# A change to a kernel

A Trainium2 kernel in raw Bass. Each change is traced through the code before it is run; then its result is given, and at the end why.

## The inputs

The reference program's inputs, by name, type and shape:

~~~text
L0_attn_a_x: float32 [4, 512, 128]
L0_attn_a_W: float32 [400, 128]
L0_attn_b_Wi: float32 [128, 128]
L0_attn_b_Wf: float32 [128, 128]
L0_attn_b_Wg: float32 [128, 128]
L0_attn_b_conv_i: float32 [128, 4]
L0_attn_b_conv_f: float32 [128, 4]
L0_attn_b_g_norm_weight: float32 [128]
L0_attn_b_Wo: float32 [128, 128]
L0_ffn_gate_w: float32 [8, 128]
L0_ffn_expert_bias: float32 [8]
L0_ffn_w1: float32 [8, 128, 352]
L0_ffn_w2: float32 [8, 352, 128]
L0_ffn_w3: float32 [8, 128, 352]
~~~

## The kernel

This version passes the check below. Parts that the changes do not touch are left out, as marked.

~~~python
from contextlib import ExitStack
import concourse.bass as bass
from concourse import mybir
F32 = mybir.dt.float32
BF16 = mybir.dt.bfloat16
I32 = mybir.dt.int32
U32 = mybir.dt.uint32
ALU = mybir.AluOpType
ACT = mybir.ActivationFunctionType
AX = mybir.AxisListType
ADD, SUB, MUL = ALU.add, ALU.subtract, ALU.mult
P = 128
B, T, C = 4, 512, 128
NT = B * T // P
TB = T // P
H, HS = 16, 8
VW = HS + 1
GH = 4
NG = H // GH
GROUPS = B * NG
NE, HID = 8, 352
HC = [(0, 128), (128, 128), (256, 96)]
HP = P * len(HC)
TOPK = 2
HT = NT // 2
JOBS = 24
LN_EPS = 1e-5
LOG_EPS = 1e-7
CONV_K = 4
# ... lines 30 to 33 left out
UNITS = 10
# ... lines 35 to 39 left out
PLAN = unit_plan()
# ... lines 41 to 47 left out
def build(nc, x, W, Wi, Wf, Wg, conv_i, conv_f, gnw, Wo, gate_w, ebias, w1, w2, w3, out):
# ... lines 49 to 54 left out
    with ExitStack() as ctx:
        def sb(name, shape, dt=F32):
            return ctx.enter_context(nc.sbuf_tensor(name, shape, dt))
        def sem(name):
            return ctx.enter_context(nc.semaphore(name))
        ps = ctx.enter_context(nc.psum_tensor("ps", [P, 8, 512], F32))
# ... lines 61 to 63 left out
        ones = sb("ones", [P, P])
        trib = sb("trib", [P, P], BF16)
        onesb = sb("onesb", [P, P], BF16)
# ... lines 67 to 72 left out
        mhalf = sb("mhalf", [P, HT])
        ebt = sb("ebt", [P, NE])
        WT = sb("WT", [P, 3 * C + H])
        gwT = sb("gwT", [P, NE])
        xt = sb("xt", [P, NT, C])
        xh = sb("xh", [P, NT, C])
        xT = sb("xT", [P, NT * P])
# ... lines 80 to 91 left out
        s_dve = sem("s_dve")
# ... lines 93 to 98 left out
        s_xT = sem("s_xT")
        s_out = sem("s_out")
        count = {"dve": 0, "act": 0, "pool": 0}
        def link(ins, sems={"dve": s_dve, "act": s_act, "pool": s_pool}, engs={"dve": nc.vector, "act": nc.scalar, "pool": nc.gpsimd}, who="dve"):
            count[who] += 1
            ins.then_inc(sems[who], 1)
            engs[who].wait_ge(sems[who], count[who])
        def bc(ap, shape):
            return ap.to_broadcast(shape)
        def norm_stats(n, hf):
            v = nc.vector
            t = range(HT * hf, HT * hf + HT)
            for i in t:
                ins = v.bn_stats(st6[:, i, :], xt[:, i, :])
            link(ins)
            for i in t:
                ins = v.bn_aggr(mv[:, i, :], st6[:, i, :])
            ins.then_inc(s_var, 1)
        def norm_root(n, hf):
            g = nc.gpsimd
            t = slice(HT * hf, HT * hf + HT)
            g.wait_ge(s_var, 2 * n + hf + 1)
            link(g.tensor_scalar(lnv[:, t], mv[:, t, 1], LN_EPS, None, ADD), who="pool")
            g.tensor_tensor(lnr[:, t], lnv[:, t], mhalf[:, :], ALU.pow).then_inc(s_std, 1)
        def norm_apply(n, hf):
            v = nc.vector
            if n:
                v.wait_ge(s_xTp, 4 * n - 2 + 2 * hf)
            v.wait_ge(s_std, 2 * n + hf + 1)
            for i in range(HT * hf, HT * hf + HT):
                v.tensor_scalar(xh[:, i, :], xt[:, i, :], mv[:, i, 0:1], lnr[:, i:i + 1], SUB, MUL).then_inc(s_norm, 1)
        def turn_tensor(n, c, bank):
            pe = nc.tensor
            pe.wait_ge(s_norm, NT * n + 4 * c + 4)
            for k in range(4):
                i = 4 * c + k
                ins = pe.transpose(ps[:, bank, P * k:P * k + P], xh[:, i, :], ident[:, :])
            ins.then_inc(s_xTp, 1)
        def turn_scalar(n, c, bank):
            a = nc.scalar
            a.wait_ge(s_xTp, 4 * n + c + 1)
            a.activation(xT[:, 512 * c:512 * c + 512], ps[:, bank, :], ACT.Copy).then_inc(s_xT, 1)
# ... lines 141 to 153 left out
        first = sb("first", [P, NE])
# ... lines 155 to 157 left out
        slots = sb("slots", [P, 2, TOPK, HT], U32)
        jobf = sb("jobf", [P, JOBS])
        job_expert = sb("job_expert", [P, 2, JOBS], I32)
# ... lines 161 to 194 left out
        OT = asb("OT", [P, 7, P])
# ... lines 196 to 233 left out
        s_Y = sem("s_Y")
        s_xa = sem("s_xa")
        BK_S, BK_D, BK_OFF, BK_DIA, BK_T = 0, 3, 5, 6, 7
# ... lines 237 to 334 left out
        def proj_tensor(b):
# ... lines 336 to 349 left out
            for t in range(TB):
                i = TB * b + t
                ins = pe.matmul(ps[:, 4 + t // 2, 256 * (t % 2):256 * (t % 2) + C + H], xT[:, P * i:P * i + P],
                                WT[:, 2 * C:3 * C + H], start=True, stop=True)
            ins.then_inc(s_vzp, 1)
        def gates_tensor(hf):
# ... lines 356 to 360 left out
            for o, m in ((0, tri), (HT * H, ones)):
                ins = pe.matmul(ps[:, 6, o:o + HT * H], m[:, :], lg[:, HT * hf:HT * hf + HT, :].rearrange("p t h -> p (t h)"),
# ... lines 363 to 365 left out
            for b in range(2 * hf, 2 * hf + 2):
# ... lines 367 to 370 left out
                for i in range(TB):
                    ins = pe.transpose(ps[0:H, 7, P * i:P * i + P], Gt[:, b, i, :], ident[:, :])
# ... lines 373 to 498 left out
        LAG = 4
        LAST = UNITS * (GROUPS + 2) + LAG + 4
        def at(U, offset, stage, width=1):
# ... lines 502 to 504 left out
        def scores_tensor(G, u):
# ... lines 506 to 520 left out
            if kind == "diag":
                for j in range(TB):
                    ins = block(P * j, P, r, j, P * j)
            elif kind == "far":
                block(0, 384, r, 0, P)
                ins = block(384, P, r, 2, 3 * P)
            else:
                block(0, 256, r, 1, 2 * P)
                ins = block(256, 256, r + 1, 1, 2 * P)
            ins.then_inc(s_S, 1)
# ... lines 531 to 541 left out
        def sums_tensor(G, n):
# ... lines 543 to 545 left out
            if n == 0:
                pe.wait_ge(s_vp, len(PAIR) * (b + 1))
                pe.wait_ge(s_Q, UNITS * (G + 1))
                if G:
                    pe.wait_ge(s_Oo, G)
            if n == NOFF:
                pe.wait_ge(s_PD, GH * (G + 1))
# ... lines 553 to 555 left out
            for r in range(GH):
                u, col = block_at(r, i, j)
                ins = pe.matmul(ps[32 * r:32 * r + VW, bank, P * i:P * i + P], vp[:, b % 2, n, GH * g + r, :],
                                PP[:, G % 2, u, col:col + P], start=(n in (0, NOFF)), stop=False, skip_group_check=True)
            ins.then_inc(s_pv, 1)
        def turn_sums_tensor(G, part2):
            pe = nc.tensor
            if part2:
                pe.wait_ge(s_Y, 2 * G + 1)
                pe.wait_ge(s_Od, G + 1)
            else:
                pe.wait_ge(s_Oo, G + 1)
                if G:
                    pe.wait_ge(s_Y, 2 * G)
            for k in range(4) if part2 else range(3):
                ins = pe.transpose(ps[:, BK_T, P * k:P * k + P], OT[:, (3 if part2 else 0) + k, :], ident[:, :])
            ins.then_inc(s_OT, 1)
        def heads_tensor():
            pe = nc.tensor
            pe.wait_ge(s_gT, B)
            pe.wait_ge(s_vz, 2 * B)
# ... lines 577 to 579 left out
            for U in range(LAST):
                if U < UNITS * GROUPS:
                    scores_tensor(*divmod(U, UNITS))
# ... lines 583 to 589 stand in the diff
            for k in (BK_OFF, BK_DIA):
                v.memset(ps[:, k, :], 0.0).then_inc(s_zb, 1)
            for U in range(LAST):
                if U < UNITS * GROUPS:
# ... lines 594 to 598 left out
                at(U, 2 * UNITS + LAG - 4, lambda G, n: take_sums_vector(G, False))
                at(U, 2 * UNITS + LAG, lambda G, n: take_sums_vector(G, True))
                at(U, 2 * UNITS + LAG - 1, lambda G, n: combine_vector(G, False))
                at(U, 2 * UNITS + LAG + 3, lambda G, n: combine_vector(G, True))
# ... lines 603 to 609 stand in the diff
            v.wait_ge(s_OT, 2 * G + 1 + part2)
            turned = ps[:, BK_T, :].rearrange("p (k r c) -> p k r c", r=GH, c=32)[:, :, :, 0:VW]
            hs = slice(GH * g, GH * g + GH)
            if not part2:
                v.tensor_tensor(tmp[:], turned[:, 0:3], bc(rowf[:, b, 1:TB, hs].unsqueeze(3), [P, 3, GH, VW]), MUL).then_inc(s_Y, 1)
                return
            v.wait_ge(s_Y, 2 * G + 1)
            link(v.tensor_copy(YS[:, 0, hs, :], turned[:, 0]))
            v.tensor_tensor(YS[:, 1:TB, hs, :], turned[:, 1:4], tmp[:], ADD).then_inc(s_Y, 1)
            v.wait_ge(s_Y, 2 * G + 2)
            if g == NG - 1:
# ... lines 621 to 623 left out
                v.tensor_tensor(xb, xb, YS[:, :, :, 0:HS], ADD).then_inc(s_xa, 1)
                v.wait_ge(s_xa, b + 1)
        def square_scalar(G, u):
# ... lines 627 to 630 left out
            if G >= 2 and u == 0:
                a.wait_ge(s_pv, UNITS * (G - 1))
            a.activation(PP[:, G % 2, u, :], A[:, U % 4, :], ACT.Square, bias=feps[:, b:b + 1]).then_inc(s_Q, 1)
# ... lines 634 to 640 left out
        def take_sums_vector(G, diagonal):
            v = nc.vector
            v.wait_ge(s_pv, UNITS * G + (UNITS if diagonal else NOFF))
# ... lines 644 to 649 left out
        def heads_scalar():
            a = nc.scalar
            a.wait_ge(s_fs, 2)
            for G in range(GROUPS):
                for u in range(UNITS):
# ... lines 655 to 661 stand in the diff
                for r in range(GH):
                    u = PLAN.index(("diag", r))
                    hh = GH * G + r
                    g.wait_ge(s_E, hh + 1)
# ... lines 666 to 672 stand in the diff
        rows = sb("rows", [P, 4, C])
        rowsT = sb("rowsT", [P, 2, P])
        silu = sb("silu", [P, 2, HP])
        hid = sb("hid", [P, 2, HP])
        ysb = sb("ysb", [P, 4, C])
# ... lines 678 to 680 left out
        s_rd = sem("s_rd")
        s_re = sem("s_re")
        s_M = sem("s_M")
        s_rank = sem("s_rank")
        s_slot = sem("s_slot")
        s_job = sem("s_job")
        s_rk = sem("s_rk")
        s_scat = [sem("s_scat0"), sem("s_scat1")]
        s_row = [sem(f"s_row{k}") for k in range(4)]
        s_rTp = sem("s_rTp")
        s_rT = sem("s_rT")
        s_AB = sem("s_AB")
# ... lines 693 to 696 left out
        s_yp = sem("s_yp")
        s_y = sem("s_y")
        s_yst = [sem(f"s_yst{k}") for k in range(4)]
        s_gat = [sem(f"s_gat{k}") for k in range(B)]
        s_xm = sem("s_xm")
        PJ = JOBS // 4
        def weights_sync():
            sp = nc.sync
            sp.wait_ge(s_part, PARTS * B)
            sp.wait_ge(s_gpart, GPARTS * B)
            sp.dma_start(w13[:, :, 0, 0:HID], w1.rearrange("e c h -> c e h")).then_inc(s_ww, 16)
            sp.dma_start(w13[:, :, 1, 0:HID], w3.rearrange("e c h -> c e h")).then_inc(s_ww, 16)
# ... lines 709 to 757 stand in the diff
            def e8(ap):
# ... lines 759 to 784 stand in the diff
                link(v.tensor_tensor(Q8[:], Q8[:], iom(), MUL))
                link(v.tensor_reduce(m2[:, :], Q8[:], AX.X, ALU.min))
                link(v.tensor_tensor(oh[:, k], iom(), e8(m2[:, :]), ALU.is_equal))
                if k == 0:
                    link(v.scalar_tensor_tensor(V8[:], oh[:, 0], NEG, V8[:], MUL, ADD))
                else:
# ... lines 791 to 800 stand in the diff
                link(v.tensor_tensor_scan(cumE[:].rearrange("p e t -> p (e t)"), carry1[:].rearrange("p e t -> p (e t)"),
                                          totE[:].rearrange("p e t -> p (e t)"), 0.0, MUL, ADD))
                link(v.tensor_tensor(cmp16[:], bc(cumE[:, :, HT - 1:HT], [P, NE, HT]), bc(io128[:, :].unsqueeze(1), [P, NE, HT]), ALU.is_gt))
                link(v.tensor_reduce(tiles[:, :], cmp16[:], AX.X, ADD))
                link(v.tensor_tensor_scan(ends[:, :], ones[:, 0:NE], tiles[:, :], 0.0, MUL, ADD))
                link(v.tensor_tensor(first[:, :], ends[:, :], tiles[:, :], SUB))
                link(v.tensor_scalar(first[:, :], first[:, :], float(P), None, MUL))
# ... lines 808 to 814 stand in the diff
                if m >= 2:
                    v.wait_ge(s_xm, m - 1)
                link(v.tensor_copy(slots[:, hf], slotf[:]))
                link(v.tensor_tensor(cmpj[:], bc(iojob[:, :].unsqueeze(2), [P, JOBS, NE]), bc(ends[:, :].unsqueeze(1), [P, JOBS, NE]), ALU.is_ge))
# ... lines 819 to 825 stand in the diff
            g = nc.gpsimd
# ... lines 827 to 841 stand in the diff
                g.wait_ge(s_slot, TOPK * (m + 1))
                g.wait_ge(s_job, m + 1)
                g.wait_ge(s_zero, 32)
            g.indirect_dma_start(xr[hf], bass.IndirectOffsetOnAxis(ap=slots[:, hf, k, i:i + 1], axis=0),
                                 xs[k][:, HT * hf + i, :], None).then_inc(s_scat[hf], 16)
        def gather_pool(m):
            g, hf = nc.gpsimd, m % 2
            for k in range(4):
                g.wait_ge(s_yst[k], 16 * PJ * (m + 1))
            for i in range(HT):
                for k in range(TOPK):
                    g.indirect_dma_start(xs[k][:, HT * hf + i, :], None, yr[hf],
                                         bass.IndirectOffsetOnAxis(ap=slots[:, hf, k, i:i + 1], axis=0)).then_inc(s_gat[2 * hf + i // TB], 16)
        def add_vector(m):
            v, hf = nc.vector, m % 2
            for b in range(2 * hf, 2 * hf + 2):
                t = slice(TB * b, TB * b + TB)
                v.wait_ge(s_gat[b], 16 * TOPK * TB * (m // 2 + 1))
                link(v.tensor_tensor(xh[:, t, :], xs[0][:, t, :], xh[:, t, :], ADD))
                ins = v.tensor_tensor(xt[:, t, :], xt[:, t, :], xh[:, t, :], ADD)
            ins.then_inc(s_xm, 1)
            v.wait_ge(s_xm, m + 1)
        def looped(eng, step, lo, hi, last):
            for s in range(4 * lo):
                step(s // 4, s % 4, s)
            with eng.Fori(lo, hi) as q:
                for k in range(4):
                    step(q, k, None)
            for s in range(4 * hi, last + 1):
                step(s // 4, s % 4, s)
        def before(q, k, d):
            return (q - (d - k + 3) // 4, (k - d) % 4)
        def after(q, k):
            return (q, k + 1) if k < 3 else (q + 1, 0)
        def jobs_sync(m):
            sp = nc.sync
            hf = m % 2
            sp.wait_ge(s_scat[hf], 16 * TOPK * HT * (m // 2 + 1))
            def load(q, k):
                sp.wait_ge(s_rTp, JOBS * m + 4 * q + k - 3)
                sp.dma_start(rows[:, k, :], xr[hf][bass.ds((4 * q + k) * P, P), :]).then_inc(s_row[k], 16)
            def store(q, k):
                sp.wait_ge(s_y, JOBS * m + 4 * q + k + 1)
                sp.dma_start(yr[hf][bass.ds((4 * q + k) * P, P), :], ysb[:, k, :]).then_inc(s_yst[k], 16)
            def step(q, k, s):
                if s is None or s < JOBS:
                    if s is None or m or s >= 4:
                        load(q, k)
                    else:
                        sp.dma_start(rows[:, k, :], xr[hf][P * k:P * k + P, :]).then_inc(s_row[k], 16)
                if s is None or s >= 5:
                    store(*before(q, k, 5))
            looped(sp, step, 2, PJ, JOBS + 4)
        def jobs_tensor(m):
            pe = nc.tensor
            hf = m % 2
            pe.wait_ge(s_job, m + 1)
            if m == 0:
                pe.wait_ge(s_ww, 16 * 5)
            def turn(q, k):
                J = JOBS * m + 4 * q + k
                pe.wait_ge(s_row[k], 16 * (PJ * m + q + 1))
                if m or not isinstance(J, int) or J >= 2:
                    pe.wait_ge(s_rT, J - 1)
                pe.transpose(ps[:, 5 + k % 2, 0:P], rows[:, k, :], ident[:, :]).then_inc(s_rTp, 1)
            def up(q, k):
                J = JOBS * m + 4 * q + k
                pe.wait_ge(s_wj, J + 1)
                pe.wait_ge(s_rT, J + 1)
                if m or not isinstance(J, int) or J >= 2:
                    pe.wait_ge(s_hid, J - 1)
                for w in range(2):
                    for c in range(len(HC)):
                        ins = pe.matmul(ps[:, 2 * (k % 2) + w, P * c:P * c + P],
                                        wj[:, k % 2, w, P * c:P * c + P], rowsT[:, k % 2, :],
                                        start=True, stop=True)
                    ins.then_inc(s_AB, 1)
            def down(q, k):
                e = pe.value_load(job_expert[0:1, hf, bass.ds(4 * q + k, 1)], min_val=0, max_val=NE - 1)
                J = JOBS * m + 4 * q + k
                pe.wait_ge(s_hid, J + 1)
                if m or not isinstance(J, int) or J >= 1:
                    pe.wait_ge(s_y, J)
                for c, (h0, hw) in enumerate(HC):
                    ins = pe.matmul(ps[:, 7, 0:P], hid[0:hw, k % 2, P * c:P * c + P], w2s[0:hw, bass.ds(e, 1), c, :].squeeze(1),
# ... lines 927 to 932 stand in the diff
                    up(q, k)
# ... lines 934 to 958 stand in the diff
                if m or not isinstance(J, int) or J >= 2:
                    v.wait_ge(s_AB, 2 * (J - 1))
                v.tensor_copy(wj[:, k % 2, :, :].rearrange("p w h -> p (w h)"),
                              w13[:, bass.ds(e, 1), :, :].rearrange("p e w h -> p (e w h)")).then_inc(s_wj, 1)
            def mix(q, k):
                J = JOBS * m + 4 * q + k
                v.wait_ge(s_silu, J + 1)
                v.wait_ge(s_AB, 2 * J + 2)
# ... lines 967 to 1010 stand in the diff
        s_gg = sem("s_gg")
        s_osq = sem("s_osq")
        s_og = sem("s_og")
        s_ho = sem("s_ho")
        s_osb = sem("s_osb")
        s_ms = sem("s_ms")
        s_rt = sem("s_rt")
# ... lines 1018 to 1143 stand in the diff
            proj_sync()
            fill_sync()
            sp.wait_ge(s_fill, 64)
# ... lines 1147 to 1151 left out
            sp.wait_ge(s_xa, B)
# ... lines 1153 to 1155 left out
            for hf in range(2):
                sp.wait_ge(s_xm, hf + 3)
                sp.dma_start(out_rows[:, HT * hf:HT * hf + HT, :], xt[:, HT * hf:HT * hf + HT, :]).then_inc(s_out, 16)
            sp.wait_ge(s_out, 32)
        @block.gpsimd
        def _(g):
# ... lines 1162 to 1173 stand in the diff
        def _(a):
            for hf in range(2):
                proj_scalar(2 * hf)
                proj_scalar(2 * hf + 1)
# ... lines 1178 to 1191 stand in the diff
            for hf in range(2):
                proj_tensor(2 * hf)
# ... lines 1194 to 1207 stand in the diff
            for hf in range(2):
                norm_stats(0, hf)
                norm_apply(0, hf)
            for hf in range(2):
# ... lines 1212 to 1217 left out
                gate_rows_vector(2 * hf)
                if hf == 0:
                    for k in range(5, 10):
# ... lines 1221 to 1234 stand in the diff
        'L0_attn_b_conv_f', 'L0_attn_b_g_norm_weight', 'L0_attn_b_Wo', 'L0_ffn_gate_w', 'L0_ffn_expert_bias',
        'L0_ffn_w1', 'L0_ffn_w2', 'L0_ffn_w3']
def kernel(**inputs):
# ... lines 1238 to 1251 left out
~~~

## The check

Each version is built for the chip and then run in the instruction-level simulator with its race detector on. The run must end, and the outputs must be finite and agree with the reference within bounds. A version can fail by a data race, a semaphore race, a deadlock, NaN or inf, wrong values, a read of memory that it has not written, or a refusal by the build. The simulator fills memory that was never written with NaN and refuses most reads of bytes that still belong to an earlier tile.

## Change 1, to the kernel above

~~~diff
--- before.py
+++ after.py
@@ -583,7 +583,7 @@
                 at(U, UNITS + LAG, lambda G, n: sums_tensor(G, n), UNITS)
                 at(U, 2 * UNITS + LAG - 2, lambda G, n: turn_sums_tensor(G, False))
                 at(U, 2 * UNITS + LAG + 2, lambda G, n: turn_sums_tensor(G, True))
-                prepare_tensor(0, U)
+                prepare_heads_tensor(U)
         def heads_vector():
             v = nc.vector
             v.wait_ge(s_vz, 2 * B)
@@ -603,7 +603,8 @@
                 b, k = divmod(U - 1, UNITS * NG)
                 if b + 1 < B and k % 2 == 0 and k < 20:
                     parts_vector(b + 1, k // 2)
-                prepare_vector(0, U)
+                for stage in stages_at(IN_HEADS, U):
+                    prepare_vector(0, stage)
         def combine_vector(G, part2):
             v = nc.vector
             b, g = divmod(G, NG)
@@ -655,7 +656,8 @@
                     if PLAN[u][0] == "diag":
                         gate_scalar(G, PLAN[u][1])
                     square_scalar(G, u)
-                    prepare_scalar(0, UNITS * G + u)
+                    for stage in stages_at(IN_HEADS, UNITS * G + u):
+                        prepare_scalar(0, stage)
         def heads_pool():
             g = nc.gpsimd
             for G in range(GROUPS):
@@ -666,7 +668,7 @@
                     g.wait_ge(s_Q, UNITS * G + u + 1)
                     w = PP[:, G % 2, u, :]
                     g.tensor_tensor(w, w, E[:, hh % 4, :], MUL).then_inc(s_PD, 1)
-                    prepare_pool(0, UNITS * G + u)
+                    prepare_heads_pool(UNITS * G + u)
                 if G % NG == 1 and G // NG + 1 < B:
                     decayed_pool(G // NG + 1)
         att.close()
@@ -709,49 +711,56 @@
             sp.wait_ge(s_store, STORES * B)
             for k, (h0, hw) in enumerate(HC):
                 sp.dma_start(w2s[0:hw, :, k, :], w2[:, h0:h0 + hw, :].rearrange("e p c -> p e c")).then_inc(s_ww, 16)
-        PREP_STATS, PREP_APPLY, PREP_TURN, PREP_LOGITS = 98, 103, 109, 129
-        PREP_SOFTMAX, PREP_EXP, PREP_TOP, PREP_RANKS, PREP_SLOTS, PREP_SCALE = 130, 131, 133, 139, 140, 144
-        def turned_free(m):
-            if m == 0:
-                return lambda U: nc.tensor.wait_ge(s_Y, 2 * ((U - 2 * UNITS - LAG - 3) // UNITS + 1))
-            return lambda U: None
-        def prepare_tensor(m, U=None):
+        IN_HEADS = {"stats": 98, "apply": 103, "turn0": 109, "turn1": 119, "logits": 129, "softmax": 130, "exp": 131,
+                    "top": 133, "first": 134, "second": 136, "ranks": 139, "slots": 140, "experts": 142, "scale": 144}
+        IN_JOBS = {"stats": 0, "apply": 1, "turn0": 3, "turn1": 4, "logits": 5, "softmax": 5, "exp": 6, "top": 7,
+                   "first": 7, "second": 8, "ranks": 9, "slots": 10, "experts": 11, "scale": 11}
+        LO = 3
+        def prep_bank(m):
+            return ps[:, BK_T if m == 0 else 4, :]
+        def prepare_tensor(m, stage, U=None):
             pe = nc.tensor
             n, hf = 1 + 2 * (m // 2), m % 2
-            for k in range(2):
-                if U in (None, PREP_TURN + 10 * k):
-                    turned_free(m)(U)
-                    if U is None and k:
-                        pe.wait_ge(s_xT, 4 * n + 2 * hf + k)
-                    turn_tensor(n, 2 * hf + k, BK_T)
-            if U in (None, PREP_LOGITS):
-                turned_free(m)(U)
-                pe.wait_ge(s_xT, 4 * n + 2 * hf + 2)
+            first_turn = 4 * n + 2 * hf
+            if m == 0 and stage in ("turn0", "turn1", "logits", "ranks"):
+                pe.wait_ge(s_Y, 2 * ((U - 2 * UNITS - LAG - 3) // UNITS + 1))
+            if stage == "turn0":
+                if m:
+                    pe.wait_ge(s_rk, m)
+                turn_tensor(n, 2 * hf, BK_T if m == 0 else 4)
+            if stage == "turn1":
+                pe.wait_ge(s_xT, first_turn + 1)
+                turn_tensor(n, 2 * hf + 1, BK_T if m == 0 else 4)
+            if stage == "logits":
+                pe.wait_ge(s_xT, first_turn + 2)
                 for i in range(HT):
                     ii = HT * hf + i
-                    ins = pe.matmul(ps[:, BK_T, NE * i:NE * i + NE], xT[:, P * ii:P * ii + P], gwT[:, :], start=True, stop=True)
+                    ins = pe.matmul(prep_bank(m)[:, NE * i:NE * i + NE], xT[:, P * ii:P * ii + P], gwT[:, :], start=True, stop=True)
                 ins.then_inc(s_lgp, 1)
-            if U in (None, PREP_RANKS):
-                turned_free(m)(U)
+            if stage == "ranks":
                 pe.wait_ge(s_M, m + 1)
                 pe.wait_ge(s_const, NCONST)
                 flat = chosen[:].rearrange("p t e -> p (t e)")
-                pe.matmul(ps[:, BK_T, 0:64], trib[:, :], flat, start=True, stop=True)
-                pe.matmul(ps[:, BK_T, 64:128], onesb[:, :], flat, start=True, stop=True).then_inc(s_rank, 1)
-            for at_, s_, c in ((PREP_TURN + 2, s_xT, 4 * n + 2 * hf + 1), (PREP_TURN + 12, s_xT, 4 * n + 2 * hf + 2),
-                               (PREP_LOGITS + 2, s_rd, m + 1), (PREP_RANKS + 2, s_rk, m + 1)):
-                if U == at_:
-                    pe.wait_ge(s_, c)
-        def prepare_scalar(m, U=None):
+                pe.matmul(prep_bank(m)[:, 0:64], trib[:, :], flat, start=True, stop=True)
+                pe.matmul(prep_bank(m)[:, 64:128], onesb[:, :], flat, start=True, stop=True).then_inc(s_rank, 1)
+        def prepare_heads_tensor(U):
+            for stage, place in IN_HEADS.items():
+                if U == place:
+                    prepare_tensor(0, stage, U)
+            for stage, sem_, c in (("turn0", s_xT, 5), ("turn1", s_xT, 6), ("logits", s_rd, 1), ("ranks", s_rk, 1)):
+                if U == IN_HEADS[stage] + 2:
+                    nc.tensor.wait_ge(sem_, c)
+        def prepare_scalar(m, stage):
             a = nc.scalar
             n, hf = 1 + 2 * (m // 2), m % 2
-            for k in range(2):
-                if U in (None, PREP_TURN + 10 * k):
-                    turn_scalar(n, 2 * hf + k, BK_T)
-            if U in (None, PREP_EXP):
+            if stage in ("turn0", "turn1"):
+                turn_scalar(n, 2 * hf + int(stage[-1]), BK_T if m == 0 else 4)
+            if stage == "exp":
                 a.wait_ge(s_rd, m + 1)
                 a.activation(L8[:], L8[:], ACT.Exp).then_inc(s_re, 1)
-        def prepare_vector(m, U=None):
+        def stages_at(places, s):
+            return [stage for stage, place in places.items() if place == s]
+        def prepare_vector(m, stage):
             v = nc.vector
             n, hf = 1 + 2 * (m // 2), m % 2
             ht = slice(HT * hf, HT * hf + HT)
@@ -759,26 +768,28 @@
                 return bc(ap.unsqueeze(2), [P, HT, NE])
             def iom():
                 return bc(iom8[:, :].unsqueeze(1), [P, HT, NE])
-            if U in (None, PREP_STATS):
+            if stage == "stats":
+                if m >= 2:
+                    v.wait_ge(s_xr, HT * (hf + 1))
                 norm_stats(n, hf)
-            if U in (None, PREP_APPLY):
+            if stage == "apply":
                 norm_apply(n, hf)
-            if U in (None, PREP_SOFTMAX):
+            if stage == "softmax":
                 v.wait_ge(s_lgp, m + 1)
                 if m == 0:
                     v.wait_ge(s_eb, 16)
                     v.wait_ge(s_const, NCONST)
-                lgt = ps[:, BK_T, 0:64].rearrange("p (t e) -> p t e", e=NE)
+                lgt = prep_bank(m)[:, 0:64].rearrange("p (t e) -> p t e", e=NE)
                 link(v.tensor_reduce(m1[:, :], lgt, AX.X, ALU.max))
                 v.tensor_tensor(L8[:], lgt, e8(m1[:, :]), SUB).then_inc(s_rd, 1)
-            if U in (None, PREP_TOP):
+            if stage == "top":
                 v.wait_ge(s_re, m + 1)
                 link(v.tensor_reduce(m1[:, :], L8[:], AX.X, ADD))
                 link(v.reciprocal(m1[:, :], m1[:, :]))
                 link(v.tensor_tensor(L8[:], L8[:], e8(m1[:, :]), MUL))
                 link(v.tensor_tensor(V8[:], L8[:], bc(ebt[:, :].unsqueeze(1), [P, HT, NE]), ADD))
             for k in range(TOPK):
-                if U not in (None, PREP_TOP + 1 + 2 * k):
+                if stage != ("first", "second")[k]:
                     continue
                 link(v.tensor_reduce(m1[:, :], V8[:], AX.X, ALU.max))
                 link(v.tensor_tensor(Q8[:], V8[:], e8(m1[:, :]), ALU.is_equal))
@@ -791,10 +802,10 @@
                     v.tensor_tensor(chosen[:], oh[:, 0], oh[:, 1], ADD).then_inc(s_M, 1)
                 link(v.tensor_tensor(Q8[:], oh[:, k], L8[:], MUL))
                 link(v.tensor_reduce(wts[:, k, :], Q8[:], AX.X, ADD))
-            if U in (None, PREP_SLOTS):
+            if stage == "slots":
                 v.wait_ge(s_rank, m + 1)
-                rank = ps[:, BK_T, 0:64].rearrange("p (t e) -> p t e", e=NE)
-                tot = ps[:, BK_T, 64:128].rearrange("p (t e) -> p e t", e=NE)
+                rank = prep_bank(m)[:, 0:64].rearrange("p (t e) -> p t e", e=NE)
+                tot = prep_bank(m)[:, 64:128].rearrange("p (t e) -> p e t", e=NE)
                 v.tensor_copy(base[:], rank)
                 v.tensor_copy(totE[:], tot).then_inc(s_rk, 1)
                 v.wait_ge(s_rk, m + 1)
@@ -808,7 +819,7 @@
                 link(v.tensor_tensor(cumE[:], cumE[:], totE[:], SUB))
                 link(v.tensor_tensor(cumE[:], cumE[:], bc(first[:, :].unsqueeze(2), [P, NE, HT]), ADD))
                 link(v.tensor_tensor(base[:], base[:], cumE[:].rearrange("p e t -> p t e"), ADD))
-            if U in (None, PREP_SLOTS + 2):
+            if stage == "experts":
                 for k in range(TOPK):
                     link(v.tensor_tensor(Q8[:], oh[:, k], base[:], MUL))
                     link(v.tensor_reduce(slotf[:, k, :], Q8[:], AX.X, ADD))
@@ -819,7 +830,7 @@
                 link(v.tensor_reduce(jobf[:, :], cmpj[:], AX.X, ADD))
                 link(v.tensor_scalar(jobf[:, :], jobf[:, :], float(NE - 1), None, ALU.min))
                 v.tensor_copy(job_expert[:, hf, :], jobf[:, :]).then_inc(s_job, 1)
-            if U in (None, PREP_SCALE):
+            if stage == "scale":
                 for k in range(TOPK):
                     v.tensor_tensor(xs[k][:, ht, :], xh[:, ht, :], bc(wts[:, k, :].unsqueeze(2), [P, HT, C]), MUL).then_inc(s_slot, 1)
         def pad_pool():
@@ -827,15 +838,16 @@
             g.wait_ge(s_part, PARTS * B)
             g.wait_ge(s_gpart, GPARTS * B)
             g.memset(w13[:, :, :, HID:HP], 0.0).then_inc(s_pad, 1)
-        def prepare_pool(m, U=None):
-            n, hf = 1 + 2 * (m // 2), m % 2
-            if U is None or UNITS * 9 + 7 == U:
-                norm_root(n, hf)
-            if U is None or U >= UNITS * 14 + 2:
-                turn = 0 if U is None else GH * (U // UNITS - 14) + [u for u in range(UNITS) if PLAN[u][0] == "diag"].index(U % UNITS) - 1
-                todo = range(TOPK * HT) if U is None else range(3 * turn, min(3 * turn + 3, TOPK * HT))
-                for r in todo:
-                    scatter_pool(m, *divmod(r, TOPK), first=(r == 0))
+        def prepare_heads_pool(U):
+            if U == UNITS * 9 + 7:
+                norm_root(1, 0)
+            if U >= UNITS * 14 + 2:
+                turn = GH * (U // UNITS - 14) + [u for u in range(UNITS) if PLAN[u][0] == "diag"].index(U % UNITS) - 1
+                for r in range(3 * turn, min(3 * turn + 3, TOPK * HT)):
+                    scatter_pool(0, *divmod(r, TOPK), first=(r == 0))
+        def scatters_pool(m):
+            for r in range(TOPK * HT):
+                scatter_pool(m, *divmod(r, TOPK), first=(r == 0))
         def scatter_pool(m, i, k, first):
             g, hf = nc.gpsimd, m % 2
             if first:
@@ -927,6 +939,8 @@
                                     start=(c == 0), stop=(c == len(HC) - 1))
                 ins.then_inc(s_yp, 1)
             def step(q, k, s):
+                for stage in stages_at(IN_JOBS, s) if hf == 0 else []:
+                    prepare_tensor(m + 1, stage)
                 if s is None or s < JOBS - 1:
                     turn(*after(q, k))
                 if s is None or s < JOBS:
@@ -934,25 +948,41 @@
                 if s is None or 1 <= s:
                     down(*before(q, k, 1))
             turn(0, 0)
-            looped(pe, step, 1, PJ - 1, JOBS)
+            looped(pe, step, 1 if hf else LO, PJ - 1, JOBS)
         def jobs_scalar(m):
-            a = nc.scalar
-            def step(q, k, s):
+            a, hf = nc.scalar, m % 2
+            def take_rows(q, k):
+                J = JOBS * m + 4 * q + k
+                a.wait_ge(s_rTp, J + 1)
+                if m or not isinstance(J, int) or J >= 2:
+                    a.wait_ge(s_AB, 2 * (J - 1))
+                a.activation(rowsT[:, k % 2, :], ps[:, 5 + k % 2, 0:P], ACT.Copy).then_inc(s_rT, 1)
+            def gate(q, k):
                 J = JOBS * m + 4 * q + k
                 a.wait_ge(s_AB, 2 * J + 1)
                 if m or not isinstance(J, int) or J >= 2:
                     a.wait_ge(s_hid, J - 1)
                 a.activation(silu[:, k % 2, :], ps[:, 2 * (k % 2), 0:HP], ACT.Silu).then_inc(s_silu, 1)
-            looped(a, step, 1, PJ, JOBS - 1)
+            def take_out(q, k):
+                J = JOBS * m + 4 * q + k
+                a.wait_ge(s_yp, J + 1)
+                if m or not isinstance(J, int) or J >= 4:
+                    a.wait_ge(s_yst[k], 16 * (PJ * m + q))
+                a.activation(ysb[:, k, :], ps[:, 7, 0:P], ACT.Copy).then_inc(s_y, 1)
+            def step(q, k, s):
+                for stage in stages_at(IN_JOBS, s) if hf == 0 else []:
+                    prepare_scalar(m + 1, stage)
+                if s is None or s < JOBS - 1:
+                    take_rows(*after(q, k))
+                if s is None or s < JOBS:
+                    gate(q, k)
+                if s is None or s >= 1:
+                    take_out(*before(q, k, 1))
+            take_rows(0, 0)
+            looped(a, step, 1 if hf else LO, PJ - 1, JOBS)
         def jobs_vector(m):
             v = nc.vector
             hf = m % 2
-            def take_rows(q, k):
-                J = JOBS * m + 4 * q + k
-                v.wait_ge(s_rTp, J + 1)
-                if m or not isinstance(J, int) or J >= 2:
-                    v.wait_ge(s_AB, 2 * (J - 1))
-                v.tensor_copy(rowsT[:, k % 2, :], ps[:, 5 + k % 2, 0:P]).then_inc(s_rT, 1)
             def take_weights(q, k):
                 e = v.value_load(job_expert[0:1, hf, bass.ds(4 * q + k, 1)], min_val=0, max_val=NE - 1)
                 J = JOBS * m + 4 * q + k
@@ -967,44 +997,34 @@
                 if m or not isinstance(J, int) or J >= 2:
                     v.wait_ge(s_yp, J - 1)
                 v.tensor_tensor(hid[:, k % 2, :], silu[:, k % 2, :], ps[:, 2 * (k % 2) + 1, 0:HP], MUL).then_inc(s_hid, 1)
-            def take_out(q, k):
-                J = JOBS * m + 4 * q + k
-                v.wait_ge(s_yp, J + 1)
-                if m or not isinstance(J, int) or J >= 4:
-                    v.wait_ge(s_yst[k], 16 * (PJ * m + q))
-                v.tensor_copy(ysb[:, k, :], ps[:, 7, 0:P]).then_inc(s_y, 1)
             def step(q, k, s):
                 if s is None or s < JOBS - 1:
-                    take_rows(*after(q, k))
                     take_weights(*after(q, k))
-                if s is None or s < JOBS:
-                    mix(q, k)
-                if s is None or s >= 1:
-                    take_out(*before(q, k, 1))
+                mix(q, k)
+                for stage in stages_at(IN_JOBS, s) if hf == 0 else []:
+                    prepare_vector(m + 1, stage)
             if m == 0:
                 v.wait_ge(s_ww, 16 * 5)
                 v.wait_ge(s_pad, 1)
-            take_rows(0, 0)
             take_weights(0, 0)
-            looped(v, step, 1, PJ - 1, JOBS)
+            looped(v, step, 1 if hf else LO, PJ - 1, JOBS - 1)
         win = sb("win", [P, 3, C])
         wout = sb("wout", [P, C])
-        cw = sb("cw", [P, 2, CONV_K])
+        cw = sb("cw", [P, 2, C, CONV_K])
+        wtap = sb("wtap", [P, 2, CONV_K, C])
         gn = sb("gn", [P, 1])
-        cv = sb("cv", [P, 2, 2, T])
         sg = sb("sg", [P, 2, 4, T])
         gi = sb("gi", [P, 2, T])
         rec = sb("rec", [P, 2, T])
         gg = sb("gg", [P, 2, T])
         osq = sb("osq", [P, 2, T])
         og = sb("og", [P, 2, T])
-        osb = sb("osb", [P, NT, C])
-        msq = sb("msq", [P, NT])
-        rms = sb("rms", [P, NT])
+        osb = sb("osb", [P, 2, T])
+        msq = sb("msq", [P, B, TB])
+        rms = sb("rms", [P, B, TB])
         s_wh = sem("s_wh")
+        s_wtap = sem("s_wtap")
         s_raw = sem("s_raw")
-        s_tap = sem("s_tap")
-        s_cv = sem("s_cv")
         s_sig = sem("s_sig")
         s_gi = sem("s_gi")
         s_rec = sem("s_rec")
@@ -1018,126 +1038,104 @@
         s_xr = sem("s_xr")
         def rec_sync():
             sp = nc.sync
-            for k, w in enumerate((Wi, Wf, Wg)):
+            for k, w in enumerate((Wf, Wi, Wg)):
                 sp.dma_start(win[:, k, :], w).then_inc(s_wh, 16)
             sp.dma_start(wout[:, :], Wo).then_inc(s_wh, 16)
-            sp.dma_start(cw[:, 0, :], conv_i).then_inc(s_wh, 16)
-            sp.dma_start(cw[:, 1, :], conv_f).then_inc(s_wh, 16)
+            for k, w in enumerate((conv_f, conv_i)):
+                sp.dma_start(cw[:, k, :, :].rearrange("p c n -> p (c n)"), w.rearrange("c n -> (c n)").partition_broadcast(P)).then_inc(s_wh, 16)
             sp.dma_start(gn[:, :], gnw.rearrange("(d a) -> d a", a=1)).then_inc(s_wh, 16)
+        def taps_pool():
+            g = nc.gpsimd
+            g.wait_ge(s_wh, 16 * 7)
+            for k in range(2):
+                for tap in range(CONV_K):
+                    g.tensor_tensor(wtap[:, k, tap, :], win[:, k, :], cw[:, k, :, tap], MUL).then_inc(s_wtap, 1)
         def raw_bank(b, k):
-            return ps[:, 6 if k == 2 else 2 + k, :]
-        def square_bank(hf):
-            return ps[:, 1 if hf else 7, :]
-        def rec_tensor():
+            return ps[:, 5 * (b % 2) + k, :]
+        REC_T = 3
+        def project_tensor(b):
             pe = nc.tensor
-            pe.wait_ge(s_wh, 16 * 7)
-            def project(b):
-                pe.wait_ge(s_xT, 8 + b + 1)
-                if b:
-                    pe.wait_ge(s_gg, b)
-                    pe.wait_ge(s_cv, 2 * b)
-                for k in range(3):
-                    pe.matmul(raw_bank(b, k), win[:, k, :], xT[:, T * b:T * b + T], start=True, stop=True).then_inc(s_raw, 1)
-            def finish(b):
-                pe.wait_ge(s_og, b + 1)
-                pe.wait_ge(s_osq, b + 1)
-                if b >= 2:
-                    pe.wait_ge(s_osb, b - 1)
-                for t in range(TB):
-                    pe.matmul(ps[:, 4 + b % 2, P * t:P * t + P], og[:, b % 2, P * t:P * t + P], wout[:, :], start=True, stop=True)
-                for t in range(TB):
-                    i = TB * b + t
-                    ins = pe.matmul(square_bank(b // 2)[:, i:i + 1], osq[:, b % 2, P * t:P * t + P], ones[:, 0:1], start=True, stop=True)
-                ins.then_inc(s_ho, 1)
-            for b in range(B):
-                if b >= 2:
-                    pe.wait_ge(s_xT, 8 + b - 1)
-                turn_tensor(2, b, b % 2)
-                project(b)
-                if b:
-                    finish(b - 1)
-            finish(B - 1)
-        def rec_scalar():
+            if b:
+                pe.wait_ge(s_xT, 8 + b)
+            turn_tensor(2, b, REC_T)
+            pe.wait_ge(s_xT, 8 + b + 1)
+            if b == 0:
+                pe.wait_ge(s_wtap, 2 * CONV_K)
+            if b >= 2:
+                pe.wait_ge(s_ms, b - 1)
+                pe.wait_ge(s_osb, b - 1)
+            for k in range(2):
+                for d in range(CONV_K):
+                    ins = pe.matmul(raw_bank(b, k)[:, d:T], wtap[:, k, CONV_K - 1 - d, :], xT[:, T * b:T * b + T - d],
+                                    start=(d == 0), stop=(d == CONV_K - 1))
+                ins.then_inc(s_raw, 1)
+            pe.matmul(raw_bank(b, 2), win[:, 2, :], xT[:, T * b:T * b + T], start=True, stop=True).then_inc(s_raw, 1)
+        def finish_tensor(b):
+            pe = nc.tensor
+            pe.wait_ge(s_og, b + 1)
+            pe.wait_ge(s_osq, b + 1)
+            for t in range(TB):
+                pe.matmul(raw_bank(b, 1)[:, P * t:P * t + P], og[:, b % 2, P * t:P * t + P], wout[:, :], start=True, stop=True)
+            for t in range(TB):
+                ins = pe.matmul(raw_bank(b, 0)[:, t:t + 1], osq[:, b % 2, P * t:P * t + P], ones[:, 0:1], start=True, stop=True)
+            ins.then_inc(s_ho, 1)
+        def sigmoids_scalar(b):
             a = nc.scalar
-            for b in range(B):
-                turn_scalar(2, b, b % 2)
-                for k in range(2):
-                    a.wait_ge(s_raw, 3 * b + k + 1)
-                    if b >= 2 and k == 0:
-                        a.wait_ge(s_gi, b - 1)
-                    a.activation(cv[:, b % 2, k, :], raw_bank(b, k), ACT.Identity,
-                                 scale=cw[:, k, CONV_K - 1:CONV_K]).then_inc(s_tap, 1)
-                a.wait_ge(s_raw, 3 * b + 3)
-                if b >= 2:
-                    a.wait_ge(s_gg, b - 1)
-                    a.wait_ge(s_rec, b - 1)
-                a.activation(sg[:, b % 2, 3, :], raw_bank(b, 2), ACT.Sigmoid).then_inc(s_sig, 1)
-                a.wait_ge(s_cv, 2 * b + 2)
-                a.activation(sg[:, b % 2, 2, :], cv[:, b % 2, 0, :], ACT.Sigmoid).then_inc(s_sig, 1)
-                a.activation(sg[:, b % 2, 1, :], cv[:, b % 2, 1, :], ACT.Sigmoid, scale=-1.0).then_inc(s_sig, 1)
-                a.activation(sg[:, b % 2, 0, :], cv[:, b % 2, 1, :], ACT.Sigmoid).then_inc(s_sig, 1)
-                a.wait_ge(s_rec, b + 1)
-                if b >= 2:
-                    a.wait_ge(s_ho, b - 1)
-                a.activation(osq[:, b % 2, :], rec[:, b % 2, :], ACT.Square).then_inc(s_osq, 1)
-                if b:
-                    take_out_scalar(b - 1)
-            take_out_scalar(B - 1)
-        def take_out_scalar(b):
-            nc.scalar.wait_ge(s_ho, b + 1)
-            nc.scalar.activation(osb[:, TB * b:TB * b + TB, :].rearrange("p t c -> p (t c)"), ps[:, 4 + b % 2, :], ACT.Copy).then_inc(s_osb, 1)
-        def rec_vector():
-            v = nc.vector
-            v.wait_ge(s_wh, 16 * 7)
-            for b in range(B):
-                if b % 2 == 0:
-                    add_vector(b // 2)
-                    norm_stats(2, b // 2)
-                    norm_apply(2, b // 2)
-                for k in range(2):
-                    v.wait_ge(s_tap, 2 * b + k + 1)
-                    for tap in range(CONV_K - 1):
-                        d = CONV_K - 1 - tap
-                        acc = cv[:, b % 2, k, d:T]
-                        ins = v.scalar_tensor_tensor(acc, raw_bank(b, k)[:, 0:T - d], cw[:, k, tap:tap + 1], acc, MUL, ADD)
-                        if tap < CONV_K - 2:
-                            link(ins)
-                    ins.then_inc(s_cv, 1)
-                v.wait_ge(s_sig, 4 * b + 1)
-                if b >= 2:
-                    v.wait_ge(s_og, b - 1)
-                v.scalar_tensor_tensor(gg[:, b % 2, :], raw_bank(b, 2), gn[:, 0:1], sg[:, b % 2, 3, :], MUL, MUL).then_inc(s_gg, 1)
-                v.wait_ge(s_sig, 4 * b + 4)
-                v.wait_ge(s_cv, 2 * b + 2)
-                link(v.tensor_tensor(gi[:, b % 2, :], cv[:, b % 2, 0, :], sg[:, b % 2, 2, :], MUL))
-                v.tensor_tensor(gi[:, b % 2, :], gi[:, b % 2, :], sg[:, b % 2, 1, :], MUL).then_inc(s_gi, 1)
-                v.wait_ge(s_gi, b + 1)
-                if b >= 2:
-                    v.wait_ge(s_osq, b - 1)
-                v.tensor_tensor_scan(rec[:, b % 2, :], sg[:, b % 2, 0, :], gi[:, b % 2, :], 0.0, MUL, ADD).then_inc(s_rec, 1)
-            for hf in range(2):
-                t = slice(HT * hf, HT * hf + HT)
-                v.wait_ge(s_ho, 2 * hf + 2)
-                v.tensor_scalar(msq[:, t], square_bank(hf)[:, t], 1.0 / C, LN_EPS, MUL, ADD).then_inc(s_ms, 1)
-                v.wait_ge(s_rt, hf + 1)
-                v.wait_ge(s_osb, 2 * hf + 2)
-                for i in range(HT * hf, HT * hf + HT):
-                    v.scalar_tensor_tensor(xt[:, i, :], osb[:, i, :], rms[:, i:i + 1], xt[:, i, :], MUL, ADD).then_inc(s_xr, 1)
-            v.wait_ge(s_xr, NT)
-        def rec_pool():
+            turn_scalar(2, b, REC_T)
+            a.wait_ge(s_raw, 3 * b + 1)
+            if b >= 2:
+                a.wait_ge(s_rec, b - 1)
+                a.wait_ge(s_gg, b - 1)
+            a.activation(sg[:, b % 2, 1, :], raw_bank(b, 0), ACT.Sigmoid, scale=-1.0).then_inc(s_sig, 1)
+            a.activation(sg[:, b % 2, 0, :], raw_bank(b, 0), ACT.Sigmoid).then_inc(s_sig, 1)
+            a.wait_ge(s_raw, 3 * b + 2)
+            a.activation(sg[:, b % 2, 2, :], raw_bank(b, 1), ACT.Sigmoid).then_inc(s_sig, 1)
+            a.wait_ge(s_raw, 3 * b + 3)
+            a.activation(sg[:, b % 2, 3, :], raw_bank(b, 2), ACT.Sigmoid).then_inc(s_sig, 1)
+        def squares_scalar(b):
+            a = nc.scalar
+            a.wait_ge(s_rec, b + 1)
+            if b >= 2:
+                a.wait_ge(s_ho, b - 1)
+            a.activation(osq[:, b % 2, :], rec[:, b % 2, :], ACT.Square).then_inc(s_osq, 1)
+        def take_output_scalar(b):
+            a = nc.scalar
+            a.wait_ge(s_ho, b + 1)
+            if b >= 2:
+                a.wait_ge(s_xr, TB * (b - 1))
+            a.activation(osb[:, b % 2, :], raw_bank(b, 1), ACT.Copy).then_inc(s_osb, 1)
+        def recur_vector(b):
+            v = nc.vector
+            v.wait_ge(s_sig, 4 * b + 3)
+            link(v.tensor_tensor(gi[:, b % 2, :], raw_bank(b, 1), sg[:, b % 2, 2, :], MUL))
+            v.tensor_tensor(gi[:, b % 2, :], gi[:, b % 2, :], sg[:, b % 2, 1, :], MUL).then_inc(s_gi, 1)
+            v.wait_ge(s_gi, b + 1)
+            if b >= 2:
+                v.wait_ge(s_osq, b - 1)
+                v.wait_ge(s_og, b - 1)
+            v.tensor_tensor_scan(rec[:, b % 2, :], sg[:, b % 2, 0, :], gi[:, b % 2, :], 0.0, MUL, ADD).then_inc(s_rec, 1)
+            v.wait_ge(s_sig, 4 * b + 4)
+            v.scalar_tensor_tensor(gg[:, b % 2, :], raw_bank(b, 2), gn[:, 0:1], sg[:, b % 2, 3, :], MUL, MUL).then_inc(s_gg, 1)
+        def output_vector(b):
+            v = nc.vector
+            v.wait_ge(s_ho, b + 1)
+            v.tensor_scalar(msq[:, b, :], raw_bank(b, 0)[:, 0:TB], 1.0 / C, LN_EPS, MUL, ADD).then_inc(s_ms, 1)
+            v.wait_ge(s_rt, b + 1)
+            v.wait_ge(s_osb, b + 1)
+            for t in range(TB):
+                i = TB * b + t
+                v.scalar_tensor_tensor(xt[:, i, :], osb[:, b % 2, P * t:P * t + P], rms[:, b, t:t + 1], xt[:, i, :], MUL, ADD).then_inc(s_xr, 1)
+        def product_pool(b):
             g = nc.gpsimd
-            for b in range(B):
-                if b % 2 == 0:
-                    norm_root(2, b // 2)
-                g.wait_ge(s_gg, b + 1)
-                g.wait_ge(s_rec, b + 1)
-                if b >= 2:
-                    g.wait_ge(s_ho, b - 1)
-                g.tensor_tensor(og[:, b % 2, :], rec[:, b % 2, :], gg[:, b % 2, :], MUL).then_inc(s_og, 1)
-            for hf in range(2):
-                t = slice(HT * hf, HT * hf + HT)
-                g.wait_ge(s_ms, hf + 1)
-                g.tensor_tensor(rms[:, t], msq[:, t], mhalf[:, :], ALU.pow).then_inc(s_rt, 1)
+            g.wait_ge(s_gg, b + 1)
+            g.wait_ge(s_rec, b + 1)
+            if b >= 2:
+                g.wait_ge(s_ho, b - 1)
+            g.tensor_tensor(og[:, b % 2, :], rec[:, b % 2, :], gg[:, b % 2, :], MUL).then_inc(s_og, 1)
+        def rms_pool(b):
+            g = nc.gpsimd
+            g.wait_ge(s_ms, b + 1)
+            g.tensor_tensor(rms[:, b, :], msq[:, b, :], mhalf[:, 0:TB], ALU.pow).then_inc(s_rt, 1)
         block = ctx.enter_context(nc.Block())
         @block.sync
         def _(sp):
@@ -1162,12 +1160,25 @@
             const_pool()
             heads_pool()
             pad_pool()
-            prepare_pool(1)
+            norm_root(1, 1)
+            taps_pool()
+            scatters_pool(1)
             gather_pool(0)
+            norm_root(2, 0)
             gather_pool(1)
-            rec_pool()
-            prepare_pool(2)
-            prepare_pool(3)
+            product_pool(0)
+            norm_root(2, 1)
+            product_pool(1)
+            rms_pool(0)
+            product_pool(2)
+            rms_pool(1)
+            norm_root(3, 0)
+            product_pool(3)
+            rms_pool(2)
+            rms_pool(3)
+            scatters_pool(2)
+            norm_root(3, 1)
+            scatters_pool(3)
             gather_pool(2)
             gather_pool(3)
         @block.scalar
@@ -1178,14 +1189,25 @@
                 gates_scalar(hf)
                 decays_scalar(hf)
             heads_scalar()
-            prepare_scalar(1)
             jobs_scalar(0)
             jobs_scalar(1)
-            rec_scalar()
-            for m in (2, 3):
-                prepare_scalar(m)
-            for m in (2, 3):
-                jobs_scalar(m)
+            sigmoids_scalar(0)
+            sigmoids_scalar(1)
+            squares_scalar(0)
+            take_output_scalar(0)
+            sigmoids_scalar(2)
+            squares_scalar(1)
+            take_output_scalar(1)
+            sigmoids_scalar(3)
+            squares_scalar(2)
+            take_output_scalar(2)
+            squares_scalar(3)
+            prepare_scalar(2, "turn0")
+            prepare_scalar(2, "turn1")
+            prepare_scalar(2, "exp")
+            take_output_scalar(3)
+            jobs_scalar(2)
+            jobs_scalar(3)
         @block.tensor
         def _(pe):
             weights_tensor()
@@ -1194,14 +1216,21 @@
                 proj_tensor(2 * hf + 1)
                 gates_tensor(hf)
             heads_tensor()
-            prepare_tensor(1)
             jobs_tensor(0)
             jobs_tensor(1)
-            rec_tensor()
-            for m in (2, 3):
-                prepare_tensor(m)
-            for m in (2, 3):
-                jobs_tensor(m)
+            project_tensor(0)
+            project_tensor(1)
+            finish_tensor(0)
+            project_tensor(2)
+            finish_tensor(1)
+            project_tensor(3)
+            finish_tensor(2)
+            for stage in ("turn0", "turn1", "logits"):
+                prepare_tensor(2, stage)
+            finish_tensor(3)
+            prepare_tensor(2, "ranks")
+            jobs_tensor(2)
+            jobs_tensor(3)
         @block.vector
         def _(v):
             v.wait_ge(s_x, 64)
@@ -1221,14 +1250,29 @@
                         parts_vector(0, k)
                 gate_rows_vector(2 * hf + 1)
             heads_vector()
-            prepare_vector(1)
             jobs_vector(0)
             jobs_vector(1)
-            rec_vector()
-            for m in (2, 3):
-                prepare_vector(m)
-            for m in (2, 3):
-                jobs_vector(m)
+            for hf in range(2):
+                add_vector(hf)
+                norm_stats(2, hf)
+                norm_apply(2, hf)
+                if hf == 0:
+                    recur_vector(0)
+                    recur_vector(1)
+            output_vector(0)
+            recur_vector(2)
+            output_vector(1)
+            recur_vector(3)
+            for stage in ("stats", "apply"):
+                prepare_vector(2, stage)
+            output_vector(2)
+            for stage in ("softmax", "top", "first", "second"):
+                prepare_vector(2, stage)
+            output_vector(3)
+            for stage in ("slots", "experts", "scale"):
+                prepare_vector(2, stage)
+            jobs_vector(2)
+            jobs_vector(3)
             add_vector(2)
             add_vector(3)
 _INS = ['L0_attn_a_x', 'L0_attn_a_W', 'L0_attn_b_Wi', 'L0_attn_b_Wf', 'L0_attn_b_Wg', 'L0_attn_b_conv_i',
~~~

### Trace

**1. The diff.**
- Heads hunks: `prepare_*(0, U)` becomes stages named in `IN_HEADS`, same places (98 to 144).
- Prepare functions: one stage per call; PSUM bank `BK_T` (7) for m=0, otherwise bank 4. New waits on `s_rk` and `s_xr`.
- Pool: `norm_root` is split from the scatters.
- `jobs_*`: an even m carries the stages of m+1 in steps 0 to 11 (`LO = 3`). `take_rows` and `take_out` move from vector to scalar.
- Buffers: `cv` goes, `cw` grows, `wtap` is new, `osb` shrinks.
- Recurrence: the convolution is folded into matmuls. Banks are `5*(b%2)+k`, turns use bank 3, and sems `s_tap`, `s_cv` give way to `s_wtap`.
- Engine blocks are reordered.

**2. Heads stages.** Old places: top+1=134, top+3=136, slots+2=142. New: first 134, second 136, experts 142. The tensor waits two units later keep counts 5, 6, 1, 1. Each stage that writes bank 7 still waits on `s_Y`. Nothing changes for m=0.

**3. Jobs pipeline without stages.** PE step s does turn(s+1), up(s), down(s-1).
- Scalar step s-1 does take_rows(s), gate(s-1), take_out(s-2). up(s) needs `s_rT` s+1, given in scalar step s-1. down(s-1) needs `s_y` s-1, given by take_out(s-2) in the same step.
- take_out(s-2) needs `s_yp` s-1, from down(s-2) at PE step s-1. No cycle.
- Last trip: s=24 gives `before(6,0,1)` = (5,3), job 23. Vector ends at 23 and no longer needs step 24. A middle trip q=3..4 has s None, so `stages_at` is empty.
- At m=1, take_rows(0,0) has J=24 and waits `s_AB` 46, which up(22) gives.

**4. Does a stage in jobs(0) block its own producer?**
- Vector step 0 stats gives `s_var` 4. Pool `norm_root(1,1)` precedes `scatters_pool(1)`, so `s_std` reaches 4. Vector step 1 apply brings `s_norm` to 32.
- PE turn0 at step 3 needs 28. Vector step 1 needs only up(1) and older work.
- PE logits at 5 waits `s_xT` 8, from scalar turn1 at 4. Vector softmax follows mix(5); scalar exp at 6 and vector top at 7 follow. `s_M` 2 comes at vector 8, PE ranks at 9, slots at 10. Each producer's step is reachable.

**5. Bank 4.** turn0 waits `s_rk` m, turn1 waits `s_xT` first_turn+1, logits +2, and ranks waits `s_M`, raised after softmax on the same vector queue. Each overwrite follows its reader. The previous bank-4 user before m=1 is in omitted lines; the printed `BK_D = 3`, `BK_OFF = 5` suggest a D bank, whose gates would be consumed before `s_PD`.

**6. Shared buffers across m and m+1.** `slots` and `job_expert` are indexed by hf. `chosen`, `L8`, `base` are rewritten only after `s_rank`, `s_re`, `s_rk` of the earlier m. For m=3, `v.wait_ge(s_xm, m - 1)` is 2, already met by add_vector(1).

**7. Scalar writing `rowsT` over freed attention space.** It waits `s_rTp`; that turn waits `s_row`, from a load. Whether `jobs_sync(0)` follows `sp.wait_ge(s_xa, B)` is in lines 1153 to 1155, left out. The `s_rTp` chain itself includes PE having finished heads.

**8. Could `taps_pool` hang before `scatters_pool(1)`?** It waits `s_wh` 112: 3+1+2+1 = 7 DMAs. The call of `rec_sync` is left out. Were it after `jobs_sync(1)`, a cycle would form. No printed line places it there, so this stays a residual risk.

**9. Convolution values.** `win` order is Wf, Wi, Wg and `cw` order conv_f, conv_i. Tap 3-d goes with output `[d:T]` and input `[0:T-d]`, matching the old sum. `cw[:, k, :, tap]` scales output channels, so folding is exact algebra. d=0 with `start` covers all 512 columns; d=1..3 then add where bits are set, as the Trainium skill's page on PSUM (Partial Sum Buffer) describes. One bank holds 512 fp32.

**10. Space and operands.** `cv` frees 8192 bytes and `osb` 4096; `cw` adds 4064 and `wtap` 4096. The total falls. Pool touches only SBUF in `taps_pool`, `product_pool`, `rms_pool`. Vector instructions take one PSUM tensor each.

**11. Recurrence banks.** b=0 uses 0,1,2; b=1 uses 5,6,7; b=2 uses 0,1,2.
- project(1) writes bank 7, last read by scalar take_out(47). It waits `s_xT` 9, incremented by a later scalar instruction; ScalarE is strict FIFO in the PSUM page of the Trainium skill.
- project(2) waits `s_ms` 1 (bank 0) and `s_osb` 1 (bank 1). Bank 2's reader `gg` is covered by `s_og` 1, whose pool product waited `s_gg` 1.
- finish(0) overwrites banks 0 and 1 after `s_og` and `s_osq`. The scan follows the `gi` reads, and the squares follow the sigmoids.
- Vector reads bank b,1 after `s_sig` 4b+3 while scalar reads bank b,2: different banks. `gg` waits 4b+4.

**12. Recurrence buffers.** `sg` reuse waits `s_rec` and `s_gg` b-1; `rec` waits `s_osq` and `s_og`; `og` waits `s_ho`; `osb` waits `s_xr` 4(b-1). For b=2 that is 4, the tiles of b=0.

**13. Order by hand.** Pool: gather(0), root(2,0), gather(1), product 0, root(2,1), product 1, rms 0.
- Vector recur(0) and recur(1) need nothing from those gathers beyond the first. norm_apply(2,1) needs root(2,1), after product 0, which needs recur(0). project(2) needs `s_norm` 44 and output(0)'s `s_ms` 1.
- output(1) waits `s_rt` 2, behind product 2, which needs recur(2), earlier on vector.
- Stats of m=2 wait `s_xr` 8; apply waits `s_std` 7, behind rms 1. output(2) needs rms 2, behind product 3 and recur(3), earlier.
- Scalar exp waits `s_rd` 3; softmax precedes output(3). PE finish(3) precedes ranks, whose `s_M` 3 comes before output(3). No cycle.

**14. Into jobs(2).** turn on bank 5 waits `s_row`, thus scatters(2), thus `s_slot` 6, after output(3) read bank 5 and waited `s_osb` 4 for bank 6. Pool scatters(2) precede root(3,1), whose `s_var` 8 needs jobs(2) running. This order is necessary and present.

**15. Unrolling.** `LO = 3` adds 8 static `value_load` calls per even m on PE and on vector. Register supply is not shown.

**16. Weighing.** Nothing printed fails. The riskiest new access is project(1) writing bank 7 after scalar's take_out, closed by `pe.wait_ge(s_xT, 8 + b)`. Residual risks are the placement of `rec_sync` and register use. The forecast is a pass.

Verdict before the run: it passes the check (chance of passing: 77 in 100).

### Result

The version failed with a data race.

~~~text
RaceCondition: Single-core race (core 0)
READ(job_expert) without proper synchronization with prior op WRITE(job_expert) which is DVE instruction #792, but this READ is only synchronized with DVE instructions through #791.
Prior Instruction I-10527 : DVE TensorCopy wait:S[s_dve]>=166 out=[dt.int32@job_expert_set:[[48, 128], [1, 24]]] in=[dt.float32@jobf_set:[[24, 128], [1, 24]]]  update:S[s_job]++1
Current Instruction I-10531 : DVE TensorLoad out=[R[DVE_tmp_load_job_expert_10530]] in=[dt.int32@job_expert_set:[[48, 1], [1, 1]]] 
~~~

## Trying a fix

The message names one engine twice: I-10527, DVE instruction #792, writes `job_expert` and raises `s_job`; its `s_dve>=166` is its own wait. I-10531 is a DVE load from that tensor, synchronized only through #791. The writer is the last line of stage "experts" for m=0, and the reader is `value_load` in `take_weights(0, 0)`. No vector wait covers that increment. Before the change `take_rows(0, 0)` ran first on vector: its `s_rTp` wait followed a PE turn placed after `pe.wait_ge(s_job, m + 1)`. Moving `take_rows` to scalar removed that link. A repair can make vector wait for `s_job` m+1 before its first load. `jobs_vector` is the place that serves every m; m=1, 2 and 3 have the same gap. PE already has its own wait.

~~~diff
--- before.py
+++ after.py
@@ -1007,4 +1007,5 @@
                 v.wait_ge(s_ww, 16 * 5)
                 v.wait_ge(s_pad, 1)
+            v.wait_ge(s_job, m + 1)
             take_weights(0, 0)
             looped(v, step, 1 if hf else LO, PJ - 1, JOBS - 1)
~~~

Each "experts" stage raises `s_job` once, so count m+1 covers the write for job block m. That stage always comes earlier on the vector queue, in heads, in the preceding `jobs_vector`, or before `jobs_vector(2)`, so the wait cannot deadlock. It adds no buffer. A second lost ordering from moving `take_rows` and `take_out` may still show; the printed buffers and banks recount clean. The left-out `rec_sync` call and register supply remain the main risks. Chance of passing: 80 in 100.

The patched version passed the check.

The pass confirms the missing `s_job` wait; the patched version was not run on a chip. It cures the fault and gives up only overlap before the first load; a wait after the copy would also serve. "for m=0" is likely false: `combine_vector` still links, so m is likely 2. "m=1, 2 and 3 have the same gap" is false for 1 and 3: `mix` waits on `s_AB`, behind later `s_wj` increments.

## Why change 1 failed

For the race detector, a read on the engine that wrote needs a wait for the write's completion or an explicit drain; the Trainium skill's VectorE page says that the DRAIN after every op does not make a same-engine read-after-write safe. The copy is not a `link`, so no `s_dve` wait follows it for its own completion, and only a later wait or an explicit drain can cover it.

The open case is likely m=2. There only "scale" follows "experts", and it increments `s_slot` without a wait; then `jobs_vector(2)` begins. For m=0 the remaining `link`s of `combine_vector` likely come between. For m=1 and m=3 the later steps of the same `jobs_vector` close it.

The passing kernel had a second cover beside `take_rows(0, 0)`: `prepare_vector(3)` with its `link`s stood before the loads of m=2. The change moved that work into `jobs_vector(2)`.

A chip might be harmed: the PSUM page says the sequencer waits only for dispatch, and this load fills a register. The measured stale read on the VectorE page vanished with one intervening op; here two intervene.

The trace in hindsight. Step 3 fell short. Step 1 had noted that "`take_rows` and `take_out` move from vector to scalar"; step 3 then checked semaphore counts and cycles and did not list the waits that Vector lost, nor what remained first there, `take_weights(0, 0)`.

Step 6 checked `job_expert` only for overwriting ("indexed by hf"), not for write before read. Step 14 entered `jobs(2)` by PE's and Pool's waits alone. The printed Vector block shows `for stage in ("slots", "experts", "scale"):` directly before `jobs_vector(2)`. The printed body shows `value_load` before any wait in `take_weights`, and the two waits ahead of it are for m=0 only and on `s_ww` and `s_pad`. Step 16's "Nothing printed fails" is therefore false. The patched version adds the one wait that serves each call.

These counts hold on recount: `s_AB` 46, `s_slot` 6, `s_std` 7, and the 4064 and 4096 bytes.

To carry over. When a function's first instruction moves to another engine, or a stage full of waits between a write and a `value_load` on one engine is removed, list the waits that leave with it. Then find the wait that still covers the last write before the load, for each call.
